# A change to a kernel

A Trainium2 kernel in raw Bass. Each change is traced through the code before it is run; then its result is given, and at the end why.

## The inputs

From the reference program:

~~~python
kernel_name = 'mk_xattn_ffn_d1_seqx_r4_3cdfb0'
~~~

The reference program's inputs, by name, type and shape:

~~~text
x: float32 [128, 128, 256]
ctx_1024: float32 [128, 128, 256]
L0_xattn_Wq: float32 [256, 256]
L0_xattn_bq: float32 [256]
L0_xattn_Wk: float32 [256, 256]
L0_xattn_bk: float32 [256]
L0_xattn_Wv: float32 [256, 256]
L0_xattn_bv: float32 [256]
L0_xattn_Wo: float32 [256, 256]
L0_xattn_bo: float32 [256]
L0_ffn_W1: float32 [256, 128]
L0_ffn_b1: float32 [128]
L0_ffn_W2: float32 [128, 8]
L0_ffn_b2: float32 [8]
L0_ffn_expert_W: float32 [8, 256, 256]
L0_ffn_expert_b: float32 [8, 256]
~~~

## The kernel

This version passes the check below. Parts that the changes do not touch are left out, as marked.

~~~python
import concourse.bass as bass
from concourse import mybir
from contextlib import ExitStack
F32 = mybir.dt.float32
F32R = mybir.dt.float32r
BF16 = mybir.dt.bfloat16
U32 = mybir.dt.uint32
I32 = mybir.dt.int32
ALU = mybir.AluOpType
ACT = mybir.ActivationFunctionType
def build(nc, x, ctx, wq, bq, wk, bk, wv, bv, wo, bo, w1, b1, w2, b2, we, be, out):
    TILES, P, D = x.shape
    KC = D // P
    E = we.shape[0]
    FF = w1.shape[1]
    C = 32
    NCH = P // C
    PAIRS = D // C
    HD = C // 2
    EPS = 1e-5
    TOKENS = TILES * P
    CAP = TOKENS + P
    SPARE = E * CAP
    ROW = D + 4
    MEAN, RSTD, TOKEN = D, D + 2, D + 3
    NOBODY = 1 << 20
    SLOTS = TILES + E
    STAGES = 5
    RING = 8
    WEIGHTS = 16 * 12
    EXPERTS = 16 * (E + 1)
    POOL_MADE = 18
    MADE = 7
    FILL_STEPS = E + 4 + 3 * (E - 1) + 5
    with ExitStack() as stack:
        def sb(name, shape, dt=F32):
            return stack.enter_context(nc.sbuf_tensor(name, shape, dt))
        def bank(name):
            return stack.enter_context(nc.psum_tensor(name, [P, 512], F32))
        def sem(name):
            return stack.enter_context(nc.semaphore(name))
        buckets = nc.dram_tensor("buckets", (SPARE + P, ROW), F32, kind="Internal").ap()
        ident = sb("ident", [P, P])
        tri = sb("tri", [P, P])
        before = sb("before", [P, P], BF16)
# ... lines 46 to 57 left out
        bias_qkv = sb("bias_qkv", [P, 3 * D])
# ... lines 59 to 62 left out
        wqkv_hi = sb("wqkv_hi", [P, KC, 3 * D], F32R)
        wqkv_lo = sb("wqkv_lo", [P, KC, 3 * D], F32R)
        wo_hi = sb("wo_hi", [P, KC, D], F32R)
        wo_lo = sb("wo_lo", [P, KC, D], F32R)
# ... lines 67 to 74 left out
        w2_sb = sb("w2_sb", [FF, E])
# ... lines 76 to 82 left out
        xc_hi = sb("xc_hi", [P, 2 * D], F32R)
        xc_lo = sb("xc_lo", [P, 2 * D], F32R)
# ... lines 85 to 88 left out
        qkp = sb("qkp", [P, 2 * D])
# ... lines 90 to 101 left out
        att = sb("att", [P, D])
        attT_hi = sb("attT_hi", [P, D], F32R)
        attT_lo = sb("attT_lo", [P, D], F32R)
# ... lines 105 to 110 left out
        hT = sb("hT", [FF, P])
# ... lines 112 to 134 left out
        x3_hi = sb("x3_hi", [P, 2, D], F32R)
        x3_lo = sb("x3_lo", [P, 2, D], F32R)
        sums = sb("sums", [P, RING, D])
        token = sb("token", [P, RING], U32)
        b_xc = bank("b_xc")
        b_qk = bank("b_qk")
        b_v = bank("b_v")
        b_sc = bank("b_sc")
        b_st = bank("b_st")
        b_y = bank("b_y")
        b_z = bank("b_z")
# ... lines 146 to 164 left out
        s_t1 = sem("s_t1")
        s_xch = sem("s_xch")
        s_xcl = sem("s_xcl")
        s_qk = sem("s_qk")
        s_v = sem("s_v")
        s_qkb = sem("s_qkb")
        s_vb = sem("s_vb")
        s_exp = sem("s_exp")
        s_qkp = sem("s_qkp")
        s_qkT = sem("s_qkT")
        s_qsel = sem("s_qsel")
        s_states = sem("s_states")
        s_sc = sem("s_sc")
        s_z = sem("s_z")
        s_state = sem("s_state")
        s_scores = sem("s_scores")
# ... lines 181 to 184 left out
        s_o = sem("s_o")
        s_res0 = sem("s_res0")
        s_resT = sem("s_resT")
        s_res = sem("s_res")
        s_att = sem("s_att")
        s_attT = sem("s_attT")
        s_ath = sem("s_ath")
        s_atl = sem("s_atl")
        s_y = sem("s_y")
# ... lines 194 to 203 left out
        s_hT = sem("s_hT")
        s_lgp = sem("s_lgp")
# ... lines 206 to 208 left out
        s_rank = sem("s_rank")
# ... lines 210 to 217 left out
        s_x3h = sem("s_x3h")
        s_x3l = sem("s_x3l")
# ... lines 220 to 223 left out
        def n(t, per=1, k=0):
            i, d = t
            return 2 * per * i + per * d + k
        def half(t):
            i, d = t
            return i + d // 2
        def slot(t):
            return t[1] % 2
        def schedule(eng, step):
            def one(i, u, live):
                step(*((i, u - k) if live(k) else None for k in range(STAGES)))
            lead = STAGES + STAGES % 2
            for j in range(lead):
                one(j // 2, j % 2, lambda k: j - k >= 0)
            with eng.Fori(lead // 2, TILES // 2, 1) as i:
                for u in range(2):
                    one(i, u, lambda k: True)
            for j in range(TILES, TILES + STAGES - 1):
                one(j // 2, j % 2, lambda k: j - k < TILES)
        def tile_no(t):
            return 2 * t[0] + t[1] if isinstance(t[0], int) else TILES
        def of(dram, t):
            return dram.rearrange("(i u) p n -> i u p n", u=2)[bass.ds(half(t), 1), slot(t), :, :]\
                .rearrange("o p n -> (o p) n")
        def m(t, per=1, k=0):
            i, d = t
            return RING * per * i + per * d + k
        def turn(t):
            i, d = t
            return i + d // RING
        def slot_schedule(eng, step, begin=lambda first, how_many: None):
            begin((0, -2), RING)
            for j in range(RING):
                step(*((0, j - k) if j - k >= 0 else None for k in range(3)))
            with eng.Fori(1, SLOTS // RING, 1) as i:
                begin((i, -2), RING)
                for u in range(RING):
                    step(*((i, u - k) for k in range(3)))
            begin((SLOTS // RING, -2), 2)
            for j in range(SLOTS, SLOTS + 2):
                step(*((j // RING, j % RING - k) if j - k < SLOTS else None for k in range(3)))
        def slot_no_of(t):
            return RING * t[0] + t[1] if isinstance(t[0], int) else SLOTS
        @block.sync
        def _(sp):
# ... lines 269 to 279 left out
            def load_experts():
                for e in range(E):
                    sp.dma_start(stage_w[:, :, e, :], we[e, :, :].rearrange("(k p) n -> p k n", p=P)).then_inc(s_eld, 16)
                sp.dma_start(stage_be[:, :, :], be.rearrange("(o e) n -> o e n", o=1)).then_inc(s_eld, 16)
                sp.wait_ge(s_const, POOL_MADE)
                sp.dma_start(buckets[SPARE:SPARE + P, :], pad_row[:, :]).then_inc(s_spare, 16)
            def step(norm, project, attend, merge, route):
                if norm:
                    if tile_no(norm) >= 2:
                        sp.wait_ge(s_xb, n(norm, k=-1))
                        sp.wait_ge(s_xn, n(norm, k=-1))
                    sp.dma_start(x_in[:, slot(norm), :], of(x, norm)).then_inc(s_x[slot(norm)], 16)
                    if tile_no(norm) >= 2:
                        sp.wait_ge(s_t1, n(norm, k=-1))
                    sp.dma_start(ctx_in[:, slot(norm), :], of(ctx, norm)).then_inc(s_ctx[slot(norm)], 16)
                    if tile_no(norm) == 1:
                        load_experts()
# ... lines 297 to 302 left out
            first_rows = []
            def load_rows(first, how_many):
                if how_many == RING:
                    first_rows.extend(nc.values_load_multi_w_load_instructions(
                        row_of[0:1, bass.ds(m(first, k=2), how_many)], [mybir.EngineType.SP], min_val=0, max_val=SPARE)[1])
            def slot_step(load, transpose, multiply):
                if load:
                    r = load[1] % RING
                    first_row = first_rows.pop(0)
                    if slot_no_of(load) >= RING:
                        sp.wait_ge(s_outs[r], 16 * turn(load))
                    sp.dma_start(rows2[:, r, :], buckets[bass.ds(first_row, P), :]).then_inc(s_rows2[r], 16)
            slot_schedule(sp, slot_step, load_rows)
        @block.gpsimd
        def _(pool):
            pool.memset(ident[:, :], 0.0).then_inc(s_const, 1)
            pool.memset(tri[:, :], 1.0).then_inc(s_const, 1)
            pool.memset(before[:, :], 1.0).then_inc(s_const, 1)
# ... lines 321 to 326 left out
            pool.iota(iota8[:, :], pattern=[[1, E]], base=0, channel_multiplier=0,
                      allow_small_or_imprecise_dtypes=True).then_inc(s_const, 1)
            pool.iota(tokens[:, :], pattern=[[P, TILES]], base=0, channel_multiplier=1).then_inc(s_const, 1)
            pool.iota(pad_at[:, :], pattern=[[CAP, E]], base=0, channel_multiplier=1,
                      allow_small_or_imprecise_dtypes=True).then_inc(s_const, 1)
            pool.iota(multiples[:, :], pattern=[[P, TILES]], base=0, channel_multiplier=0,
                      allow_small_or_imprecise_dtypes=True).then_inc(s_const, 1)
            pool.iota(slot_no[:, :], pattern=[[1, SLOTS]], base=0, channel_multiplier=0,
                      allow_small_or_imprecise_dtypes=True).then_inc(s_const, 1)
            pool.wait_ge(s_const, 14)
            pool.affine_select(out=ident[:, :], in_=ident[:, :], compare_op=ALU.not_equal, fill=1.0,
# ... lines 338 to 344 left out
            def step(norm, project, attend, merge, route):
                if norm:
                    pool.wait_ge(s_mv1, n(norm, k=1))
                    pool.tensor_tensor(ve1[:, :], mv1[:, 1:2], eps_col[:, :], ALU.add).then_inc(s_ve1, 1)
                    pool.wait_ge(s_ve1, n(norm, k=1))
                    pool.tensor_tensor(rstd1[:, :], ve1[:, :], neg_half[:, :], ALU.pow).then_inc(s_rstd1, 1)
                if merge:
                    pool.wait_ge(s_res, n(merge, k=1))
                    pool.wait_ge(s_rz, n(merge, k=1))
                    pool.tensor_tensor(att[:, :], res[:, :], rz[:, :], ALU.mult).then_inc(s_att, 1)
                if attend:
                    pool.wait_ge(s_zinv, n(attend, k=1))
                    pool.tensor_tensor(z_prod[:, :], z[:, :], z_inv[:, :], ALU.mult).then_inc(s_zprod, 1)
                if project:
                    if tile_no(project) >= 2:
                        pool.wait_ge(s_x1s, n(project, k=-1))
                    pool.wait_ge(s_x[slot(project)], 16 * half(project) + 16)
                    pool.tensor_tensor(xb[:, slot(project), :], x_in[:, slot(project), :], bias_o[:, :],
                                       ALU.add).then_inc(s_xb, 1)
                if merge:
                    pool.wait_ge(s_mv2, n(merge, k=1))
                    pool.tensor_tensor(ve2[:, :], row[:, slot(merge), MEAN + 1:MEAN + 2], eps_col[:, :],
                                       ALU.add).then_inc(s_ve2, 1)
                    pool.wait_ge(s_ve2, n(merge, k=1))
                    pool.tensor_tensor(row[:, slot(merge), RSTD:RSTD + 1], ve2[:, :], neg_half[:, :],
                                       ALU.pow).then_inc(s_rstd2, 1)
                    pool.tensor_copy(row[:, slot(merge), TOKEN:TOKEN + 1].bitcast(U32),
                                     tokens[:, bass.ds(n(merge), 1)]).then_inc(s_token, 1)
                if route:
                    pool.wait_ge(s_place, n(route, k=1))
                    pool.wait_ge(s_token, n(route, k=1))
                    pool.tensor_tensor(onehots[:, :], onehots[:, :], onehot[:, :], ALU.add).then_inc(s_hots, 1)
                    pool.indirect_dma_start(buckets, bass.IndirectOffsetOnAxis(place[:, slot(route):slot(route) + 1], 0),
                                            row[:, slot(route), :], None).then_inc(s_bucket[slot(route)], 16)
            schedule(pool, step)
            pool.wait_ge(s_count, 3)
# ... lines 381 to 383 left out
            def slot_step(load, transpose, multiply):
                if multiply:
                    pool.wait_ge(s_sums, m(multiply, k=1))
                    pool.wait_ge(s_tok2, m(multiply, k=1))
                if load:
                    r = load[1] % RING
                    pool.wait_ge(s_rows2[r], 16 * turn(load) + 16)
                    pool.tensor_tensor(token[:, r:r + 1], rows2[:, r, TOKEN:TOKEN + 1].bitcast(U32), zero_u[:, :],
                                       ALU.add).then_inc(s_tok2, 1)
                if multiply:
                    r = multiply[1] % RING
                    pool.indirect_dma_start(out.rearrange("t p n -> (t p) n"),
                                            bass.IndirectOffsetOnAxis(token[:, r:r + 1], 0), sums[:, r, :], None,
                                            bounds_check=TOKENS - 1, oob_is_err=False).then_inc(s_outs[r], 16)
# ... lines 398 to 401 left out
        def _(act):
            act.preload_act_table_set("natural_log_exp_and_others")
            act.wait_ge(s_wld, WEIGHTS)
            act.activation(wqkv_hi[:, :, :], stage_small[:, :, 0:3 * D], ACT.Copy).then_inc(s_hi, 1)
            act.activation(wo_hi[:, :, :], stage_small[:, :, 3 * D:4 * D], ACT.Copy).then_inc(s_hi, 1)
            act.wait_ge(s_const, POOL_MADE)
            act.activation(ones_row[:, :], tri[0:1, :], ACT.Copy).then_inc(s_hi, 1)
            act.wait_ge(s_cst, MADE)
            def step(norm, project, attend, merge, route):
                if attend:
                    if tile_no(attend) >= 1:
                        act.wait_ge(s_rz, n(attend))
                    act.wait_ge(s_z, n(attend, k=1))
                    act.activation(z[:, :], b_z[:, 0:D], ACT.Copy).then_inc(s_zc, 1)
                    act.activation(z_ln[:, :], b_z[:, 0:D], ACT.Ln).then_inc(s_zc, 1)
                    act.wait_ge(s_zc, n(attend, 2, 2))
                    act.activation(z_inv[:, :], z_ln[:, :], ACT.Exp, scale=-1.0).then_inc(s_zinv, 1)
                if project:
                    act.wait_ge(s_qkb, n(project, k=1))
                    act.activation(qk_exp[:, :], qk[:, :], ACT.Exp).then_inc(s_exp, 1)
                if route:
                    act.wait_ge(s_x2T, n(route, k=1))
                    act.activation(x2_f[:, :], b_z[:, 0:D], ACT.Copy).then_inc(s_x2f, 1)
                if attend:
                    act.wait_ge(s_states, n(attend, k=1))
                    act.activation(state[C:2 * C, :, :], b_st[C:2 * C, 0:D].rearrange("p (a b) -> p a b", b=C),
                                   ACT.Copy).then_inc(s_state, 1)
                    act.activation(state[2 * C:P, :, :], b_st[2 * C:P, 0:D].rearrange("p (a b) -> p a b", b=C),
                                   ACT.Copy).then_inc(s_state, 1)
                if project:
                    act.activation(qk_pos[:, :], qk[:, :], ACT.Relu).then_inc(s_exp, 1)
                if route:
                    act.wait_ge(s_hid, n(route, k=1))
                    act.activation(hT[:, :], b_y[0:FF, 0:P], ACT.Relu, bias=bias_1[:, :]).then_inc(s_hT, 1)
                if norm:
                    act.wait_ge(s_t1, n(norm, k=1))
                    act.activation(xc_hi[:, :], b_xc[:, :], ACT.Copy).then_inc(s_xch, 1)
                if norm and tile_no(norm) == 2:
                    act.wait_ge(s_eld, EXPERTS)
                    act.activation(be_hi[:, :, :], stage_be[:, :, :], ACT.Copy).then_inc(s_ehi, 1)
                if norm and 2 <= tile_no(norm) < 2 + KC:
                    piece = tile_no(norm) - 2
                    act.activation(we_hi[:, piece, :, :], stage_w[:, piece, :, :], ACT.Copy).then_inc(s_ehi, 1)
                if merge:
                    act.wait_ge(s_attT, n(merge, k=1))
                    act.activation(attT_hi[:, :], b_sc[:, 0:D], ACT.Copy).then_inc(s_ath, 1)
                if project:
                    act.wait_ge(s_qkT, n(project, k=1))
                    for h in range(2):
                        act.activation(qsel[:, slot(project), :, h, :], qkT[:, 0, :, :], ACT.Copy,
                                       scale=head_sel[:, h:h + 1]).then_inc(s_qsel, 1)
                if attend:
                    act.wait_ge(s_o, n(attend, k=1))
                    act.activation(res0[:, :, :],
                                   b_o[:, :].rearrange("p (a h b) -> p a h b", h=2, b=C)[:, :, 0, :],
                                   ACT.Copy, scale=head_sel[:, 0:1]).then_inc(s_res0, 1)
            schedule(act, step)
            def slot_step(load, transpose, multiply):
                if transpose:
                    act.wait_ge(s_x3T, m(transpose, k=1))
                    act.activation(x3_hi[:, transpose[1] % 2, :], (b_xc, b_sc)[transpose[1] % 2][:, 0:D],
                                   ACT.Copy).then_inc(s_x3h, 1)
            slot_schedule(act, slot_step)
        @block.vector
        def _(dve):
# ... lines 467 to 470 left out
            for c in range(NCH):
                dve.memset(head_sel[C * c:C * c + HD, 0:1], 1.0)
                last = dve.memset(head_sel[C * c:C * c + HD, 1:2], 0.0)
            last.then_inc(s_cst, 1)
            dve.wait_ge(s_const, POOL_MADE)
            for c in range(NCH):
                for h in range(2 * PAIRS):
                    last = dve.tensor_copy(chunk_mask[C * c:C * c + C, h, :], tri[C * c:C * c + C, C * c:C * c + C])
            last.then_inc(s_cst, 1)
            dve.wait_ge(s_hi, 3)
            dve.tensor_tensor(wqkv_lo[:, :, :], stage_small[:, :, 0:3 * D], wqkv_hi[:, :, :].bitcast(F32),
                              ALU.subtract).then_inc(s_cst, 1)
            dve.tensor_tensor(wo_lo[:, :, :], stage_small[:, :, 3 * D:4 * D], wo_hi[:, :, :].bitcast(F32),
                              ALU.subtract).then_inc(s_cst, 1)
            dve.wait_ge(s_cst, MADE)
            def step(norm, project, attend, merge, route):
                if norm:
                    dve.wait_ge(s_x[slot(norm)], 16 * half(norm) + 16)
                    dve.bn_stats(st1[:, :], x_in[:, slot(norm), :]).then_inc(s_st1, 1)
                    dve.wait_ge(s_st1, n(norm, k=1))
                if route:
                    dve.wait_ge(s_rstd2, n(route, k=1))
                    dve.tensor_scalar(x2n[:, :], row[:, slot(route), 0:D], row[:, slot(route), MEAN:MEAN + 1],
                                      row[:, slot(route), RSTD:RSTD + 1], ALU.subtract, ALU.mult).then_inc(s_x2n, 1)
                if norm:
                    dve.bn_aggr(mv1[:, :], st1[:, :]).then_inc(s_mv1, 1)
                if project:
                    dve.wait_ge(s_qk, n(project, k=1))
                    dve.tensor_tensor(qk[:, :], b_qk[:, :], bias_qkv[:, 0:2 * D], ALU.add).then_inc(s_qkb, 1)
                if project:
                    dve.wait_ge(s_v, n(project, k=1))
                    dve.tensor_tensor(v[:, slot(project), :], b_v[:, 0:D], bias_qkv[:, 2 * D:3 * D],
                                      ALU.add).then_inc(s_vb, 1)
                if norm:
                    dve.wait_ge(s_rstd1, n(norm, k=1))
                    if tile_no(norm) >= 1:
                        dve.wait_ge(s_t1, n(norm))
                    dve.tensor_scalar(xn[:, :], x_in[:, slot(norm), :], mv1[:, 0:1], rstd1[:, 0:1],
                                      ALU.subtract, ALU.mult).then_inc(s_xn, 1)
                if attend:
                    dve.wait_ge(s_sc, n(attend, k=1))
                    dve.tensor_tensor(scores[:, :, :, :].rearrange("p a h b -> p (a h b)"), b_sc[:, :],
                                      chunk_mask[:, :, :].rearrange("p a b -> p (a b)"), ALU.mult).then_inc(s_scores, 1)
                if project:
                    dve.wait_ge(s_exp, n(project, 2, 2))
                    dve.scalar_tensor_tensor(qkp[:, :], qk_exp[:, :], 1.0, qk_pos[:, :], ALU.min, ALU.add).then_inc(s_qkp, 1)
                if route:
                    dve.wait_ge(s_lgp, n(route, k=1))
                    dve.tensor_tensor(logits[:, :], b_z[:, 0:E], bias_2[:, :], ALU.add).then_inc(s_pick, 1)
                    dve.wait_ge(s_pick, n(route, 3, 1))
                if merge:
                    dve.wait_ge(s_ath, n(merge, k=1))
                    dve.tensor_tensor(attT_lo[:, :], b_sc[:, 0:D], attT_hi[:, :].bitcast(F32), ALU.subtract).then_inc(s_atl, 1)
                if route:
                    dve.max(top[:, :], logits[:, :]).then_inc(s_pick, 1)
                    dve.wait_ge(s_pick, n(route, 3, 2))
                if project:
                    dve.wait_ge(s_qkp, n(project, k=1))
                    dve.transpose(qkT[:, :, :, :].rearrange("p q a b -> p (q a b)"), qkp[:, :]).then_inc(s_qkT, 1)
                if route:
                    dve.max_index(pick[:, :], top[:, :], logits[:, :]).then_inc(s_pick, 1)
                if norm:
                    dve.wait_ge(s_xch, n(norm, k=1))
                    dve.tensor_tensor(xc_lo[:, :], b_xc[:, :], xc_hi[:, :].bitcast(F32), ALU.subtract).then_inc(s_xcl, 1)
                if route:
                    if tile_no(route) >= 1:
                        dve.wait_ge(s_hots, n(route))
                    dve.wait_ge(s_pick, n(route, 3, 3))
                    dve.tensor_scalar(onehot[:, :], iota8[:, :], pick[:, 0:1], None, ALU.is_equal).then_inc(s_hot, 1)
                if norm and tile_no(norm) == 3:
                    dve.wait_ge(s_ehi, 1)
                    dve.tensor_tensor(be_lo[:, :, :], stage_be[:, :, :], be_hi[:, :, :].bitcast(F32),
                                      ALU.subtract).then_inc(s_elo, 1)
                if norm and 3 <= tile_no(norm) < 3 + KC:
                    piece = tile_no(norm) - 3
                    dve.wait_ge(s_ehi, 2 + piece)
                    dve.tensor_tensor(we_lo[:, piece, :, :], stage_w[:, piece, :, :], we_hi[:, piece, :, :].bitcast(F32),
                                      ALU.subtract).then_inc(s_elo, 1)
                if merge:
                    dve.wait_ge(s_y, n(merge, k=1))
                    dve.wait_ge(s_xb, n(merge, k=1))
                    if tile_no(merge) >= 2:
                        dve.wait_ge(s_bucket[slot(merge)], 16 * half(merge))
                    dve.tensor_tensor(row[:, slot(merge), 0:D], b_y[:, 0:D], xb[:, slot(merge), :], ALU.add).then_inc(s_x1s, 1)
                    dve.wait_ge(s_x1s, n(merge, k=1))
                    dve.bn_stats(st2[:, :], row[:, slot(merge), 0:D]).then_inc(s_st2, 1)
                    dve.wait_ge(s_st2, n(merge, k=1))
                if attend:
                    dve.wait_ge(s_res0, n(attend, k=1))
                    dve.scalar_tensor_tensor(resT[:, :, :],
                                             b_o[:, :].rearrange("p (a h b) -> p a h b", h=2, b=C)[:, :, 1, :],
                                             head_sel[:, 1:2], res0[:, :, :], ALU.mult, ALU.add).then_inc(s_resT, 1)
                if merge:
                    dve.bn_aggr(row[:, slot(merge), MEAN:MEAN + 2], st2[:, :]).then_inc(s_mv2, 1)
                if attend:
                    dve.wait_ge(s_zprod, n(attend, k=1))
                    dve.scalar_tensor_tensor(rz[:, :], z_prod[:, :], 2.0, z_inv[:, :], ALU.subtract, ALU.mult,
                                             reverse0=True).then_inc(s_rz, 1)
                    dve.wait_ge(s_resT, n(attend, k=1))
                    dve.transpose(res[:, :], resT[:, :, :].rearrange("p a b -> p (a b)")).then_inc(s_res, 1)
                if route:
                    dve.wait_ge(s_ranked, n(route, k=1))
                    dve.scalar_tensor_tensor(ranked[:, :], b_v[:, D:D + E], 1.0, onehot[:, :], ALU.mult, ALU.mult,
                                             accum_out=rank[:, :]).then_inc(s_rank, 1)
                    dve.wait_ge(s_rank, n(route, k=1))
                    dve.tensor_scalar(place[:, slot(route):slot(route) + 1], pick[:, 0:1], float(CAP), rank[:, 0:1],
                                      ALU.mult, ALU.add).then_inc(s_place, 1)
            schedule(dve, step)
            done = [0]
            def chain(ins):
                done[0] += 1
                ins.then_inc(s_fill, 1)
                dve.wait_ge(s_fill, done[0])
            dve.wait_ge(s_count, 1)
            dve.tensor_copy(count[:, :], b_v[:, 0:E]).then_inc(s_count, 1)
            dve.wait_ge(s_count, 2)
            dve.tensor_tensor(pad_place[:, :], count[:, :], pad_at[:, :], ALU.add).then_inc(s_count, 1)
            for e in range(E):
                chain(dve.tensor_scalar(over[:, :], multiples[:, :], count[0:1, e:e + 1], None, ALU.is_lt, ALU.add,
# ... lines 590 to 594 left out
            for e in range(E - 1):
                chain(dve.tensor_scalar(step_row[:, :], slot_no[:, :], fill_sum[:, e:e + 1], jump[:, e:e + 1],
                                        ALU.is_ge, ALU.mult))
                chain(dve.tensor_tensor(slot_row[:, :], slot_row[:, :], step_row[:, :], ALU.add))
                chain(dve.scalar_tensor_tensor(slot_e[:, :], slot_no[:, :], fill_sum[:, e:e + 1], slot_e[:, :],
                                               ALU.is_ge, ALU.add))
            chain(dve.tensor_scalar(slot_used[:, :], slot_no[:, :], fill_sum[:, E - 1:E], None, ALU.is_lt))
            chain(dve.scalar_tensor_tensor(slot_row[:, :], slot_row[:, :], float(SPARE), slot_used[:, :],
                                           ALU.subtract, ALU.mult))
            chain(dve.tensor_scalar(row_of[:, :], slot_row[:, :], float(SPARE), None, ALU.add))
            chain(dve.memset(expert_of[:, 0:2], 0))
            chain(dve.tensor_copy(expert_of[:, 2:2 + SLOTS], slot_e[:, :]))
            assert done[0] == FILL_STEPS
            def slot_step(load, transpose, multiply):
                if transpose:
                    dve.wait_ge(s_x3h, m(transpose, k=1))
                    dve.tensor_tensor(x3_lo[:, transpose[1] % 2, :], (b_xc, b_sc)[transpose[1] % 2][:, 0:D],
                                      x3_hi[:, transpose[1] % 2, :].bitcast(F32), ALU.subtract).then_inc(s_x3l, 1)
                if load:
                    r = load[1] % RING
                    dve.wait_ge(s_rows2[r], 16 * turn(load) + 16)
                    if slot_no_of(load) >= 2:
                        dve.wait_ge(s_x3T, m(load, k=-1))
                    dve.tensor_scalar(x3n[:, load[1] % 2, :], rows2[:, r, 0:D], rows2[:, r, MEAN:MEAN + 1],
                                      rows2[:, r, RSTD:RSTD + 1], ALU.subtract, ALU.mult).then_inc(s_x3n, 1)
                if multiply:
                    r = multiply[1] % RING
                    dve.wait_ge(s_prod, m(multiply, k=1))
                    if slot_no_of(multiply) >= RING:
                        dve.wait_ge(s_outs[r], 16 * turn(multiply))
                    dve.tensor_tensor(sums[:, r, :], (b_qk, b_v)[multiply[1] % 2][:, 0:D], rows2[:, r, 0:D],
                                      ALU.add).then_inc(s_sums, 1)
            slot_schedule(dve, slot_step)
        @block.tensor
        def _(pe):
            pe.wait_ge(s_const, POOL_MADE)
            pe.wait_ge(s_cst, MADE)
            pe.wait_ge(s_wld, WEIGHTS)
            def split_product(dst, lhs_hi, lhs_lo, rhs_hi, rhs_lo, last_of_group=True):
                parts = [(k, a, b) for k in range(KC) for a, b in
                         ((lhs_hi, rhs_hi), (lhs_hi, rhs_lo), (lhs_lo, rhs_hi))]
                for i, (k, a, b) in enumerate(parts):
                    last = pe.matmul(dst, a(k), b(k), start=(i == 0), stop=(last_of_group and i == len(parts) - 1))
                return last
            def rows(c):
                return slice(C * c, C * c + C)
            def step(norm, project, attend, merge, route):
                a = slot(attend) if attend else 0
                def score(pairs):
                    for p in pairs:
                        for c in range(NCH):
                            last = pe.matmul(b_sc[rows(c), 2 * C * p:2 * C * (p + 1)], qkT[rows(c), 1, p, :],
                                             qsel[rows(c), a, p, :, :], start=True, stop=True)
                    return last
                def attention(pairs):
                    for p in pairs:
                        for c in range(NCH):
                            last = pe.matmul(b_o[rows(c), 2 * C * p:2 * C * (p + 1)], v[rows(c), a, C * p:C * p + C],
                                             scores[rows(c), p, :, :], start=True, stop=(c == 0))
                        for c in range(1, NCH):
                            last = pe.matmul(b_o[rows(c), 2 * C * p:2 * C * (p + 1)], state[rows(c), p, :],
                                             qsel[rows(c), a, p, :, :], start=False, stop=True)
                    return last
                def project_to(dst, of_ctx, first):
                    at = D * of_ctx
                    return split_product(dst, lambda k: xc_hi[:, at + k * P:at + (k + 1) * P],
                                         lambda k: xc_lo[:, at + k * P:at + (k + 1) * P],
                                         lambda k: wqkv_hi[:, k, first:first + D], lambda k: wqkv_lo[:, k, first:first + D])
                if attend:
                    pe.wait_ge(s_qkp, n(attend, k=1))
                    if tile_no(attend) >= 3:
                        pe.wait_ge(s_pick, n(attend, 3, -8))
                    pe.matmul(b_z[:, 0:D], tri[:, :], qkp[:, 0:D], start=True, stop=True).then_inc(s_z, 1)
                if attend:
                    pe.wait_ge(s_qkT, n(attend, k=1))
                    pe.wait_ge(s_qsel, n(attend, 2, 2))
                if project:
                    pe.wait_ge(s_xcl, n(project, k=1))
                    if tile_no(project) >= 1:
                        pe.wait_ge(s_qkb, n(project))
                    project_to(b_qk[:, 0:D], 0, 0)
                if attend:
                    score(range(0, PAIRS // 2))
                if project:
                    project_to(b_qk[:, D:2 * D], 1, D).then_inc(s_qk, 1)
                if project:
                    if tile_no(project) >= 4:
                        pe.wait_ge(s_rank, n(project, k=-3))
                    project_to(b_v[:, 0:D], 1, 2 * D).then_inc(s_v, 1)
                if attend:
                    pe.wait_ge(s_vb, n(attend, k=1))
                    for p in range(PAIRS):
                        for c in range(NCH - 1, 0, -1):
                            last = pe.matmul(b_st[rows(c), C * p:C * p + C], qkp[0:C * c, D + C * p:D + C * p + C],
                                             v[0:C * c, a, C * p:C * p + C], start=True, stop=True)
                    last.then_inc(s_states, 1)
                if route:
                    pe.wait_ge(s_x2n, n(route, k=1))
                    if attend:
                        pe.wait_ge(s_zc, n(attend, 2, 2))
                    for k in range(KC):
                        last = pe.transpose(b_z[:, k * P:(k + 1) * P], x2n[:, k * P:(k + 1) * P], ident[:, :])
                    last.then_inc(s_x2T, 1)
                if attend:
                    score(range(PAIRS // 2, PAIRS)).then_inc(s_sc, 1)
                if route:
                    pe.wait_ge(s_x2f, n(route, k=1))
                    for k in range(KC):
                        last = pe.matmul(b_y[0:FF, 0:P], w1_sb[:, k, :], x2_f[:, k * P:(k + 1) * P],
                                         start=(k == 0), stop=(k == KC - 1))
                    last.then_inc(s_hid, 1)
                if norm:
                    pe.wait_ge(s_xn, n(norm, k=1))
                    pe.wait_ge(s_ctx[slot(norm)], 16 * half(norm) + 16)
                    for k in range(KC):
                        pe.transpose(b_xc[:, k * P:(k + 1) * P], xn[:, k * P:(k + 1) * P], ident[:, :])
                    for k in range(KC):
                        last = pe.transpose(b_xc[:, D + k * P:D + (k + 1) * P],
                                            ctx_in[:, slot(norm), k * P:(k + 1) * P], ident[:, :])
                    last.then_inc(s_t1, 1)
                if attend:
                    pe.wait_ge(s_state, n(attend, 2, 2))
                    if tile_no(attend) >= 1:
                        pe.wait_ge(s_resT, n(attend))
                    pe.wait_ge(s_scores, n(attend, k=1))
                if merge:
                    pe.wait_ge(s_att, n(merge, k=1))
                    for k in range(KC):
                        last = pe.transpose(b_sc[:, k * P:(k + 1) * P], att[:, k * P:(k + 1) * P], ident[:, :])
                    last.then_inc(s_attT, 1)
                if route:
                    pe.wait_ge(s_hT, n(route, k=1))
                    pe.matmul(b_z[:, 0:E], hT[:, :], w2_sb[:, :], start=True, stop=True).then_inc(s_lgp, 1)
                if attend:
                    attention(range(0, PAIRS // 2))
                if merge:
                    pe.wait_ge(s_atl, n(merge, k=1))
                    split_product(b_y[:, 0:D],
                                  lambda k: attT_hi[:, k * P:(k + 1) * P], lambda k: attT_lo[:, k * P:(k + 1) * P],
                                  lambda k: wo_hi[:, k, :], lambda k: wo_lo[:, k, :]).then_inc(s_y, 1)
                if attend:
                    attention(range(PAIRS // 2, PAIRS)).then_inc(s_o, 1)
                if route:
                    pe.wait_ge(s_hot, n(route, k=1))
                    if project:
                        pe.wait_ge(s_vb, n(project, k=1))
                    if tile_no(route) >= 1:
                        pe.wait_ge(s_hots, n(route))
                    pe.matmul(b_v[:, D:D + E], before[:, :], onehot[:, :], start=True, stop=False)
                    pe.matmul(b_v[:, D:D + E], ones[:, :], onehots[:, :], start=False, stop=True).then_inc(s_ranked, 1)
            schedule(pe, step)
            pe.wait_ge(s_hots, TILES)
            pe.wait_ge(s_rank, TILES)
            pe.matmul(b_v[:, 0:E], ones[:, :], onehots[:, :], start=True, stop=True).then_inc(s_count, 1)
            pe.wait_ge(s_fill, FILL_STEPS)
            pe.wait_ge(s_elo, 1 + KC)
            experts = []
            def load_experts(first, how_many):
                experts.extend(nc.values_load_multi_w_load_instructions(
                    expert_of[0:1, bass.ds(m(first, k=2), how_many)], [mybir.EngineType.PE], min_val=0, max_val=E - 1)[1])
            def slot_step(load, transpose, multiply):
                if not multiply and load:
                    experts.pop(0)
                if transpose:
                    h = transpose[1] % 2
                    pe.wait_ge(s_x3n, m(transpose, k=1))
                    if slot_no_of(transpose) >= 2:
                        pe.wait_ge(s_x3l, m(transpose, k=-1))
                    for k in range(KC):
                        last = pe.transpose((b_xc, b_sc)[h][:, k * P:(k + 1) * P], x3n[:, h, k * P:(k + 1) * P], ident[:, :])
                    last.then_inc(s_x3T, 1)
                if multiply:
                    h = multiply[1] % 2
                    e = experts.pop(0)
                    pe.wait_ge(s_x3l, m(multiply, k=1))
                    if slot_no_of(multiply) >= 2:
                        pe.wait_ge(s_sums, m(multiply, k=-1))
                    dst = (b_qk, b_v)[h][:, 0:D]
                    split_product(dst,
                                  lambda k: x3_hi[:, h, k * P:(k + 1) * P], lambda k: x3_lo[:, h, k * P:(k + 1) * P],
                                  lambda k: we_hi[:, k, bass.ds(e, 1), :], lambda k: we_lo[:, k, bass.ds(e, 1), :],
                                  last_of_group=False)
                    pe.matmul(dst, ones_row[:, :], be_hi[0:1, bass.ds(e, 1), :], start=False, stop=False)
                    pe.matmul(dst, ones_row[:, :], be_lo[0:1, bass.ds(e, 1), :], start=False, stop=True)\
                        .then_inc(s_prod, 1)
            slot_schedule(pe, slot_step, load_experts)
_INS = ["x", "ctx_1024", "L0_xattn_Wq", "L0_xattn_bq", "L0_xattn_Wk", "L0_xattn_bk", "L0_xattn_Wv",
        "L0_xattn_bv", "L0_xattn_Wo", "L0_xattn_bo", "L0_ffn_W1", "L0_ffn_b1", "L0_ffn_W2", "L0_ffn_b2",
        "L0_ffn_expert_W", "L0_ffn_expert_b"]
def kernel(**inputs):
# ... lines 785 to 789 left out
    for name in _INS:
        a = np.ascontiguousarray(inputs[name])
        arrays[f"in_{name}"] = a
        args.append(nc.dram_tensor(f"in_{name}", a.shape, mybir.dt.from_np(a.dtype), kind="ExternalInput").ap())
    out = nc.dram_tensor("out", arrays["in_x"].shape, F32, kind="ExternalOutput").ap()
# ... lines 795 to 797 left out
~~~

## The check

Each version is built for the chip and then run in the instruction-level simulator with its race detector on. The run must end, and the outputs must be finite and agree with the reference within bounds. A version can fail by a data race, a semaphore race, a deadlock, NaN or inf, wrong values, a read of memory that it has not written, or a refusal by the build. The simulator fills memory that was never written with NaN and refuses most reads of bytes that still belong to an earlier tile. The race detector takes semaphore waits and drains, with what follows from them, as order. Queue order serves between TensorE's matmuls and transposes, except in the row-tile case below; on another engine it does not order a compute instruction's write after an earlier compute instruction's read, whatever the distance. It also counts as data races, when nothing orders them, two engines on one PSUM bank and 32-partition quadrant, reads included; two matmuls from different row tiles of one tiling mode into one bank and quadrant; and two Pool instructions in which different Q7 cores both read or both write the same 16 partitions, the cores being counted from each operand's start partition. A wait on an engine's compute instruction covers its earlier compute instructions. Most reads of SBUF or PSUM bytes last written under another tensor's name are refused, padding included.

## Change 1, to the kernel above

~~~diff
--- before.py
+++ after.py
@@ -433,9 +433,6 @@
                 if route:
                     act.wait_ge(s_hid, n(route, k=1))
                     act.activation(hT[:, :], b_y[0:FF, 0:P], ACT.Relu, bias=bias_1[:, :]).then_inc(s_hT, 1)
-                if norm:
-                    act.wait_ge(s_t1, n(norm, k=1))
-                    act.activation(xc_hi[:, :], b_xc[:, :], ACT.Copy).then_inc(s_xch, 1)
                 if norm and tile_no(norm) == 2:
                     act.wait_ge(s_eld, EXPERTS)
                     act.activation(be_hi[:, :, :], stage_be[:, :, :], ACT.Copy).then_inc(s_ehi, 1)
@@ -445,6 +442,9 @@
                 if merge:
                     act.wait_ge(s_attT, n(merge, k=1))
                     act.activation(attT_hi[:, :], b_sc[:, 0:D], ACT.Copy).then_inc(s_ath, 1)
+                if norm:
+                    act.wait_ge(s_t1, n(norm, k=1))
+                    act.activation(xc_hi[:, :], b_xc[:, :], ACT.Copy).then_inc(s_xch, 1)
                 if project:
                     act.wait_ge(s_qkT, n(project, k=1))
                     for h in range(2):
@@ -497,10 +497,6 @@
                 if project:
                     dve.wait_ge(s_qk, n(project, k=1))
                     dve.tensor_tensor(qk[:, :], b_qk[:, :], bias_qkv[:, 0:2 * D], ALU.add).then_inc(s_qkb, 1)
-                if project:
-                    dve.wait_ge(s_v, n(project, k=1))
-                    dve.tensor_tensor(v[:, slot(project), :], b_v[:, 0:D], bias_qkv[:, 2 * D:3 * D],
-                                      ALU.add).then_inc(s_vb, 1)
                 if norm:
                     dve.wait_ge(s_rstd1, n(norm, k=1))
                     if tile_no(norm) >= 1:
@@ -529,14 +525,18 @@
                     dve.transpose(qkT[:, :, :, :].rearrange("p q a b -> p (q a b)"), qkp[:, :]).then_inc(s_qkT, 1)
                 if route:
                     dve.max_index(pick[:, :], top[:, :], logits[:, :]).then_inc(s_pick, 1)
-                if norm:
-                    dve.wait_ge(s_xch, n(norm, k=1))
-                    dve.tensor_tensor(xc_lo[:, :], b_xc[:, :], xc_hi[:, :].bitcast(F32), ALU.subtract).then_inc(s_xcl, 1)
+                if project:
+                    dve.wait_ge(s_v, n(project, k=1))
+                    dve.tensor_tensor(v[:, slot(project), :], b_v[:, 0:D], bias_qkv[:, 2 * D:3 * D],
+                                      ALU.add).then_inc(s_vb, 1)
                 if route:
                     if tile_no(route) >= 1:
                         dve.wait_ge(s_hots, n(route))
                     dve.wait_ge(s_pick, n(route, 3, 3))
                     dve.tensor_scalar(onehot[:, :], iota8[:, :], pick[:, 0:1], None, ALU.is_equal).then_inc(s_hot, 1)
+                if norm:
+                    dve.wait_ge(s_xch, n(norm, k=1))
+                    dve.tensor_tensor(xc_lo[:, :], b_xc[:, :], xc_hi[:, :].bitcast(F32), ALU.subtract).then_inc(s_xcl, 1)
                 if norm and tile_no(norm) == 3:
                     dve.wait_ge(s_ehi, 1)
                     dve.tensor_tensor(be_lo[:, :, :], stage_be[:, :, :], be_hi[:, :, :].bitcast(F32),
@@ -606,10 +606,6 @@
             chain(dve.tensor_copy(expert_of[:, 2:2 + SLOTS], slot_e[:, :]))
             assert done[0] == FILL_STEPS
             def slot_step(load, transpose, multiply):
-                if transpose:
-                    dve.wait_ge(s_x3h, m(transpose, k=1))
-                    dve.tensor_tensor(x3_lo[:, transpose[1] % 2, :], (b_xc, b_sc)[transpose[1] % 2][:, 0:D],
-                                      x3_hi[:, transpose[1] % 2, :].bitcast(F32), ALU.subtract).then_inc(s_x3l, 1)
                 if load:
                     r = load[1] % RING
                     dve.wait_ge(s_rows2[r], 16 * turn(load) + 16)
@@ -617,6 +613,10 @@
                         dve.wait_ge(s_x3T, m(load, k=-1))
                     dve.tensor_scalar(x3n[:, load[1] % 2, :], rows2[:, r, 0:D], rows2[:, r, MEAN:MEAN + 1],
                                       rows2[:, r, RSTD:RSTD + 1], ALU.subtract, ALU.mult).then_inc(s_x3n, 1)
+                if transpose:
+                    dve.wait_ge(s_x3h, m(transpose, k=1))
+                    dve.tensor_tensor(x3_lo[:, transpose[1] % 2, :], (b_xc, b_sc)[transpose[1] % 2][:, 0:D],
+                                      x3_hi[:, transpose[1] % 2, :].bitcast(F32), ALU.subtract).then_inc(s_x3l, 1)
                 if multiply:
                     r = multiply[1] % RING
                     dve.wait_ge(s_prod, m(multiply, k=1))
@@ -630,15 +630,19 @@
             pe.wait_ge(s_const, POOL_MADE)
             pe.wait_ge(s_cst, MADE)
             pe.wait_ge(s_wld, WEIGHTS)
-            def split_product(dst, lhs_hi, lhs_lo, rhs_hi, rhs_lo, last_of_group=True):
-                parts = [(k, a, b) for k in range(KC) for a, b in
+            def split_product(dst, lhs_hi, lhs_lo, rhs_hi, rhs_lo, pieces=range(KC), last_of_group=True):
+                parts = [(k, a, b) for k in pieces for a, b in
                          ((lhs_hi, rhs_hi), (lhs_hi, rhs_lo), (lhs_lo, rhs_hi))]
                 for i, (k, a, b) in enumerate(parts):
-                    last = pe.matmul(dst, a(k), b(k), start=(i == 0), stop=(last_of_group and i == len(parts) - 1))
+                    last = pe.matmul(dst, a(k), b(k), start=(k == 0 and i == 0),
+                                     stop=(last_of_group and k == KC - 1 and i == len(parts) - 1))
                 return last
             def rows(c):
                 return slice(C * c, C * c + C)
             def step(norm, project, attend, merge, route):
+                if attend and tile_no(attend) == 3:
+                    for _ in range(40):
+                        pe.matmul(b_st[:, :], wqkv_hi[:, 0, 0:P], wqkv_hi[:, 0, 0:2 * D], start=True, stop=True)
                 a = slot(attend) if attend else 0
                 def score(pairs):
                     for p in pairs:
@@ -655,39 +659,47 @@
                             last = pe.matmul(b_o[rows(c), 2 * C * p:2 * C * (p + 1)], state[rows(c), p, :],
                                              qsel[rows(c), a, p, :, :], start=False, stop=True)
                     return last
-                def project_to(dst, of_ctx, first):
+                def project_to(dst, of_ctx, first, pieces):
                     at = D * of_ctx
                     return split_product(dst, lambda k: xc_hi[:, at + k * P:at + (k + 1) * P],
                                          lambda k: xc_lo[:, at + k * P:at + (k + 1) * P],
-                                         lambda k: wqkv_hi[:, k, first:first + D], lambda k: wqkv_lo[:, k, first:first + D])
+                                         lambda k: wqkv_hi[:, k, first:first + D],
+                                         lambda k: wqkv_lo[:, k, first:first + D], pieces)
+                def output(pieces):
+                    return split_product(b_y[:, 0:D], lambda k: attT_hi[:, k * P:(k + 1) * P],
+                                         lambda k: attT_lo[:, k * P:(k + 1) * P],
+                                         lambda k: wo_hi[:, k, :], lambda k: wo_lo[:, k, :], pieces)
+                def states(pairs):
+                    for p in pairs:
+                        for c in range(NCH - 1, 0, -1):
+                            last = pe.matmul(b_st[rows(c), C * p:C * p + C], qkp[0:C * c, D + C * p:D + C * p + C],
+                                             v[0:C * c, a, C * p:C * p + C], start=True, stop=True)
+                    return last
+                early, late = range(0, KC // 2), range(KC // 2, KC)
                 if attend:
                     pe.wait_ge(s_qkp, n(attend, k=1))
+                    pe.wait_ge(s_qkT, n(attend, k=1))
+                    pe.wait_ge(s_qsel, n(attend, 2, 2))
                     if tile_no(attend) >= 3:
                         pe.wait_ge(s_pick, n(attend, 3, -8))
                     pe.matmul(b_z[:, 0:D], tri[:, :], qkp[:, 0:D], start=True, stop=True).then_inc(s_z, 1)
-                if attend:
-                    pe.wait_ge(s_qkT, n(attend, k=1))
-                    pe.wait_ge(s_qsel, n(attend, 2, 2))
+                    score(range(0, 2))
                 if project:
                     pe.wait_ge(s_xcl, n(project, k=1))
                     if tile_no(project) >= 1:
                         pe.wait_ge(s_qkb, n(project))
-                    project_to(b_qk[:, 0:D], 0, 0)
-                if attend:
-                    score(range(0, PAIRS // 2))
-                if project:
-                    project_to(b_qk[:, D:2 * D], 1, D).then_inc(s_qk, 1)
-                if project:
-                    if tile_no(project) >= 4:
-                        pe.wait_ge(s_rank, n(project, k=-3))
-                    project_to(b_v[:, 0:D], 1, 2 * D).then_inc(s_v, 1)
+                    project_to(b_qk[:, 0:D], 0, 0, early)
+                if attend:
+                    score(range(2, 4))
+                if project:
+                    project_to(b_qk[:, 0:D], 0, 0, late)
                 if attend:
                     pe.wait_ge(s_vb, n(attend, k=1))
-                    for p in range(PAIRS):
-                        for c in range(NCH - 1, 0, -1):
-                            last = pe.matmul(b_st[rows(c), C * p:C * p + C], qkp[0:C * c, D + C * p:D + C * p + C],
-                                             v[0:C * c, a, C * p:C * p + C], start=True, stop=True)
-                    last.then_inc(s_states, 1)
+                    states(range(0, PAIRS // 2))
+                if project:
+                    project_to(b_qk[:, D:2 * D], 1, D, early)
+                if attend:
+                    states(range(PAIRS // 2, PAIRS)).then_inc(s_states, 1)
                 if route:
                     pe.wait_ge(s_x2n, n(route, k=1))
                     if attend:
@@ -695,14 +707,39 @@
                     for k in range(KC):
                         last = pe.transpose(b_z[:, k * P:(k + 1) * P], x2n[:, k * P:(k + 1) * P], ident[:, :])
                     last.then_inc(s_x2T, 1)
-                if attend:
-                    score(range(PAIRS // 2, PAIRS)).then_inc(s_sc, 1)
+                if project:
+                    project_to(b_qk[:, D:2 * D], 1, D, late).then_inc(s_qk, 1)
+                if attend:
+                    score(range(4, PAIRS)).then_inc(s_sc, 1)
+                if project:
+                    if tile_no(project) >= 4:
+                        pe.wait_ge(s_rank, n(project, k=-3))
+                    project_to(b_v[:, 0:D], 1, 2 * D, early)
                 if route:
                     pe.wait_ge(s_x2f, n(route, k=1))
                     for k in range(KC):
                         last = pe.matmul(b_y[0:FF, 0:P], w1_sb[:, k, :], x2_f[:, k * P:(k + 1) * P],
                                          start=(k == 0), stop=(k == KC - 1))
                     last.then_inc(s_hid, 1)
+                if attend:
+                    pe.wait_ge(s_state, n(attend, 2, 2))
+                    if tile_no(attend) >= 1:
+                        pe.wait_ge(s_resT, n(attend))
+                    pe.wait_ge(s_scores, n(attend, k=1))
+                if merge:
+                    pe.wait_ge(s_att, n(merge, k=1))
+                    for k in range(KC):
+                        last = pe.transpose(b_sc[:, k * P:(k + 1) * P], att[:, k * P:(k + 1) * P], ident[:, :])
+                    last.then_inc(s_attT, 1)
+                if route:
+                    pe.wait_ge(s_hT, n(route, k=1))
+                    pe.matmul(b_z[:, 0:E], hT[:, :], w2_sb[:, :], start=True, stop=True).then_inc(s_lgp, 1)
+                if attend:
+                    attention(range(0, 2))
+                if project:
+                    project_to(b_v[:, 0:D], 1, 2 * D, late).then_inc(s_v, 1)
+                if attend:
+                    attention(range(2, 4))
                 if norm:
                     pe.wait_ge(s_xn, n(norm, k=1))
                     pe.wait_ge(s_ctx[slot(norm)], 16 * half(norm) + 16)
@@ -712,28 +749,15 @@
                         last = pe.transpose(b_xc[:, D + k * P:D + (k + 1) * P],
                                             ctx_in[:, slot(norm), k * P:(k + 1) * P], ident[:, :])
                     last.then_inc(s_t1, 1)
-                if attend:
-                    pe.wait_ge(s_state, n(attend, 2, 2))
-                    if tile_no(attend) >= 1:
-                        pe.wait_ge(s_resT, n(attend))
-                    pe.wait_ge(s_scores, n(attend, k=1))
-                if merge:
-                    pe.wait_ge(s_att, n(merge, k=1))
-                    for k in range(KC):
-                        last = pe.transpose(b_sc[:, k * P:(k + 1) * P], att[:, k * P:(k + 1) * P], ident[:, :])
-                    last.then_inc(s_attT, 1)
-                if route:
-                    pe.wait_ge(s_hT, n(route, k=1))
-                    pe.matmul(b_z[:, 0:E], hT[:, :], w2_sb[:, :], start=True, stop=True).then_inc(s_lgp, 1)
-                if attend:
-                    attention(range(0, PAIRS // 2))
                 if merge:
                     pe.wait_ge(s_atl, n(merge, k=1))
-                    split_product(b_y[:, 0:D],
-                                  lambda k: attT_hi[:, k * P:(k + 1) * P], lambda k: attT_lo[:, k * P:(k + 1) * P],
-                                  lambda k: wo_hi[:, k, :], lambda k: wo_lo[:, k, :]).then_inc(s_y, 1)
-                if attend:
-                    attention(range(PAIRS // 2, PAIRS)).then_inc(s_o, 1)
+                    output(early)
+                if attend:
+                    attention(range(4, 6))
+                if merge:
+                    output(late).then_inc(s_y, 1)
+                if attend:
+                    attention(range(6, PAIRS)).then_inc(s_o, 1)
                 if route:
                     pe.wait_ge(s_hot, n(route, k=1))
                     if project:
~~~

### Trace

1. The diff, in order.
 - ACT `step`: `xc_hi` (`s_t1`→`s_xch`) moves below `attT_hi`.
 - DVE `step`: `v` (`s_v`→`s_vb`) moves below `max_index`, and `xc_lo` (`s_xch`→`s_xcl`) moves below `onehot`.
 - DVE `slot_step`: `x3_lo` moves below `x3n`.
 - `split_product` gains `pieces`; start and stop depend on `k`.
 - PE adds 40 matmuls into `b_st` at attend tile 3.
 - `project_to`, `output` and `states` take halves; `s_qkT` and `s_qsel` waits move up.
 - PE `step`: score, projection, states, attention and output are interleaved over `b_sc`, `b_qk`, `b_st`, `b_v`, `b_o`, `b_y`; the `b_xc` transposes move below `attention(range(2, 4))`.

2. Shapes. `xc_hi` is [P, 2D] and takes `b_xc[:, :]`, 512 columns, so D=256, KC=2, PAIRS=8. Score pairs 0-1, 2-3, 4-7, attention pairs 0-1, 2-3, 4-5, 6-7 and states 0-3, 4-7 each cover all eight once. `early`={0}, `late`={1}.

3. Does a split group still accumulate? Early: k=0, i=0 gives start; its last has stop False as k is not 1. Late: start False, stop on i=2. With default pieces, start falls on the first of six and stop on the sixth. The slot caller passes `last_of_group` by keyword, so the new parameter does not catch it. The Trainium skill's PSUM page says a first matmul clears the written bits of its whole bank and quadrants, so starts between halves matter. `b_qk[:, 0:D]` late precedes the start on `b_qk[:, D:2 * D]`, and nothing else starts in `b_qk` before its late half. In `b_v` the rival start is `before`/`onehot`, after `project_to(b_v..., late)`. In `b_y` the hid matmul precedes both output halves, with only `b_o` work between them. In `b_o` each pair finishes its accumulation before the next pair's start. All sums survive.

4. The 40 matmuls. lead=6, so j=5 has attend (2,-1), tile 3, in static code; symbolic tiles return TILES and the filler sits only at tile 3. Could ACT still read `b_st` for tile 2? At j=4 PE passed `pe.wait_ge(s_state, n(attend, 2, 2))` = 6, after both copies. Operands are F32R, K=128, M=128, N=512, one bank; `wqkv_hi` is covered by `s_cst` 7, since DVE waited `s_hi`. States later overwrite with start=True what ACT reads (partitions 32 up, columns 0:D). Harmless to values.

5. Bank reuse before each PE write.
 - `b_z`: z matmul for attend i waits `s_pick` 3i-8, which is the logits read of route i-3, the previous step. At i=3 that is 1. The x2 transposes wait `s_zc`.
 - `b_sc`: `score(range(0, 2))` now comes before the projection. The previous step's merge readers ended at `s_atl`, waited there; with no merge, `s_scores` was waited. The merge transposes still follow `s_scores`.
 - `b_qk`: early follows `s_qkb`.
 - `b_v`: project i needs the rank read of route i-4; `s_rank` count i-3 stands before early. The V read of tile i-1 is covered by `s_vb` n(attend, k=1), now before states. The ranked write waits `s_vb` of this project.
 - `b_y`: output follows `s_hT`; the next hid follows `s_x2n`, which DVE issues after its row add was waited through `s_x1s`.
 - `b_o`: `s_resT`. `b_xc`: `s_xcl` of project i was waited this step, after both reads.
 No two engines meet on a bank.

6. SBUF reuse. Does ACT overwrite `xc_hi` while V's late half reads it? `b_v` late is issued before the norm transposes; `s_t1` sits on the last transpose, and a wait on PE covers earlier ones, matmuls completing in program order by the TensorE page. `xc_lo` follows `s_xch`, hence the same. Does DVE overwrite `qkp` under the states? Both halves precede `qk` late, whose `s_qk` DVE waits, as well as `s_sc`. `qkT`: all scores precede `s_sc`. `v[:, slot]`: its old reader is the attention of tile i-2, the previous step, before `s_v`. `attT_hi` and `attT_lo` rewrite only after `s_attT`, behind the previous output; `attT_hi`'s old DVE reader is covered by `s_atl`. `scores` follows `s_sc`, behind the earlier attention. `qsel` and `v` stay two-slotted. `state` rewrites follow `s_states`.

7. Does the interleave deadlock? A middle step, all stages live. PE's opening waits `s_qkp`, `s_qkT`, `s_qsel`, `s_xcl`, `s_vb` are all from the previous step. `s_x2n` is DVE's second act, needing Pool's previous `s_rstd2`. `s_zc` is ACT's first act. PE gives `s_states`, `s_x2T`, `s_qk`, `s_sc`; DVE then does qk, xn (Pool's `s_rstd1`, previous `s_t1`) and scores; ACT does exp, x2f, state, relu. PE passes `s_x2f`, gives hid, passes `s_state` and `s_scores`, passes `s_att` (Pool, from previous `s_res`), gives `s_attT`; ACT does hT then `attT_hi`, without `s_t1` first. PE gives `s_lgp`, `s_v`; DVE runs logits, `attT_lo`, `qkT`, pick, v, onehot. PE needs only `s_xn` and ctx for `s_t1`; ACT gives `s_xch`, DVE gives `s_xcl`. PE has `s_atl`, gives `s_y`, `s_o`; ACT qsel and res0 follow, then DVE's row, resT and rank. `s_hot` precedes everything that needs `s_ranked`. The loop closes.

8. First and last steps. j=0: only norm; PE transposes need `s_xn`, DVE `xc_lo` needs `s_xch`. j=1: project 0 has no attend; halves run consecutively. j=TILES: no norm, and `s_v` still comes. j=TILES+1: attend TILES-1 without project; `s_vb`=TILES was given the step before. j=TILES+3: only route, PE needs `s_x2n`, `s_x2f`, `s_hT`, `s_hot`, none behind a skipped block. Expert preparation: DVE's be_lo at norm 3 needs `s_ehi` 1, given by ACT at norm 2; the pieces need 2 and 3, given at norms 2 and 3. ACT's `we_hi` does not wait on DVE.

9. Slot phase, step s. DVE load s waits `s_x3T` = s-1, transposes through s-2, which PE did in step s-1. Then `x3_lo`(s-1) waits `s_x3h` = s, from PE's transpose s-1, which needs `x3n`(s-1) and `s_x3l` s-2: both given at step s-1. PE multiply s-2 needs `s_x3l` s-1, given at step s-1. Writing `x3_lo`(s-1) over tile s-3: DVE waited `s_prod` for s-3 in step s-1. `x3_hi`(s-1) waits a transpose issued after that product. SP's ring wait for slot s-8 depends on earlier sums. At s=8 that is slot 0, whose `s_outs` wait needs `s_sums` 1, given at step 2. No cycle, no race.

10. Lines left out (constants and semaphore declarations among them) hold nothing that the moves visibly touch. The riskiest new access is the write of `xc_hi` and `xc_lo` near V's split projection; `last.then_inc(s_t1, 1)`, issued behind `project_to(b_v..., late)`, closes it. The filler matmuls are closed by the previous `s_state` wait. The forecast is a pass, with residual doubt for unseen lines.

Verdict before the run: it passes the check (chance of passing: 92 in 100).

### Result

The version passed the check.

## Why change 1 passed

A near version deadlocked:

~~~text
DeadlockException: Deadlock detected!
simulate(): machine quiescent with 49 timeline(s) still parked — deadlock:
  core 0 I-1202: parked on SemWait { wait: SyncWait { sync_type: semaphore, id: 125, ant_name: Some("s_v"), wait_mode: sem_ge_imm, wait_value: Some(2), wait_reg: None }, receive_overhead_ns: 7 }
  core 0 I-1972: parked on SemWait { wait: SyncWait { sync_type: semaphore, id: 136, ant_name: Some("s_scores"), wait_mode: sem_ge_imm, wait_value: Some(1), wait_reg: None }, receive_overhead_ns: 29 }
[cut]
~~~

From that version to this one (the hunks that bear on the fault; 3 others are left out):

~~~diff
--- before.py
+++ after.py
@@ -498,8 +498,4 @@
                     dve.wait_ge(s_qk, n(project, k=1))
                     dve.tensor_tensor(qk[:, :], b_qk[:, :], bias_qkv[:, 0:2 * D], ALU.add).then_inc(s_qkb, 1)
-                if project:
-                    dve.wait_ge(s_v, n(project, k=1))
-                    dve.tensor_tensor(v[:, slot(project), :], b_v[:, 0:D], bias_qkv[:, 2 * D:3 * D],
-                                      ALU.add).then_inc(s_vb, 1)
                 if norm:
                     dve.wait_ge(s_rstd1, n(norm, k=1))
@@ -530,7 +526,8 @@
                 if route:
                     dve.max_index(pick[:, :], top[:, :], logits[:, :]).then_inc(s_pick, 1)
-                if norm:
-                    dve.wait_ge(s_xch, n(norm, k=1))
-                    dve.tensor_tensor(xc_lo[:, :], b_xc[:, :], xc_hi[:, :].bitcast(F32), ALU.subtract).then_inc(s_xcl, 1)
+                if project:
+                    dve.wait_ge(s_v, n(project, k=1))
+                    dve.tensor_tensor(v[:, slot(project), :], b_v[:, 0:D], bias_qkv[:, 2 * D:3 * D],
+                                      ALU.add).then_inc(s_vb, 1)
                 if route:
                     if tile_no(route) >= 1:
~~~

It most easily breaks where PE's second V half meets DVE. PE now runs `pe.wait_ge(s_scores, n(attend, k=1))` before `project_to(b_v[:, 0:D], 1, 2 * D, late).then_inc(s_v, 1)`, so `s_v` for a tile comes only after DVE has masked the scores of the tile before. DVE therefore has to reach `scores` before it waits on `s_v`. The moved block, `dve.wait_ge(s_v, n(project, k=1))` now below `max_index`, keeps that order.

The near version left that wait above `xn` and `scores`. In the third step, project is tile 1 and attend is tile 0. DVE would wait for `s_v` at 2, and PE for `s_scores` at 1. These are the two parked waits printed, `s_v` with value 2 and `s_scores` with value 1. The message names no engines; they follow from the code. The rule is the code's: an engine's queue goes no further than an unmet wait.

The near diff as printed also takes `xc_lo` out of its place above `onehot`; any move of `xc_hi` is not among its printed hunks. By the code neither move is needed against this cycle: `s_t1` is raised after the second V half and needs only `s_xn` and the ctx load beyond it (that split was not run).

The new placement adds no cycle: the logits, `attT_lo`, `qkT` and `pick` ahead of `v` need nothing that PE issues after `s_v`.

On a chip. No chip run of this version is shown, and a pass in the simulator leaves that open.

The trace in hindsight. The forecast was right. Step 7 decided it: it places DVE's "qk, xn" and scores before PE passes `s_scores`, and `v` only after `s_v`, which is the order the near version lacked. It did not single this out as the riskiest place; step 10 gave that to the `xc_hi` rewrite.

Step 9 has one false count: "both given at step s-1". `x3n` of slot s-1 is given there, but `s_x3l` at s-2 is raised by `x3_lo` of slot s-3, in step s-2. That is earlier, so the conclusion stands.

Step 10 left doubt for unseen lines; the pass settles it for the simulator.

To carry over. When a producer's last matmul is moved behind a wait on another engine, check that this engine raises that semaphore before it waits for the producer's own. Walk the first step in which both stages are live.
